# A change to a kernel

A Trainium2 kernel in raw Bass. Each change is traced through the code before it is run; then its result is given, and at the end why.

## The inputs

The reference program's inputs, by name, type and shape:

~~~text
x: float32 [128, 128, 128]
adj: float32 [128, 128]
L0_gnn_Wg0: float32 [128, 128]
L0_gnn_bg0: float32 [128]
L0_gnn_Wg1: float32 [128, 128]
L0_gnn_bg1: float32 [128]
L0_gnn_Wih: float32 [4, 512, 128]
L0_gnn_Whh: float32 [4, 512, 128]
L0_gnn_bih: float32 [4, 512]
L0_gnn_bhh: float32 [4, 512]
L1_gnn_W: float32 [128, 384]
L2_gnn_W1: float32 [256, 128]
L2_gnn_b1: float32 [256]
L2_gnn_g1: float32 [256]
L2_gnn_be1: float32 [256]
L2_gnn_W2: float32 [128, 256]
L2_gnn_b2: float32 [128]
L2_gnn_g2: float32 [128]
L2_gnn_be2: float32 [128]
L3_gnn_W: float32 [3, 128, 128]
L3_gnn_bias: float32 [128]
~~~

## The kernel

This version passes the check below. Parts that the changes do not touch are left out, as marked.

~~~python
from contextlib import ExitStack
import concourse.bass as bass
from concourse import mybir
ALU = mybir.AluOpType
ACT = mybir.ActivationFunctionType
AX = mybir.AxisListType
F32 = mybir.dt.float32
F32R = mybir.dt.float32r
BF16 = mybir.dt.bfloat16
P = 128
EPS = 1e-5
MASKED = -1e30
LANES = 3
LB = 8
LC = LB * P
HALF = LC // 2
GB = 4
GC = GB * P
# ... lines 19 to 161 left out
def wait_if(eng, sem, value):
    if not (isinstance(value, int) and value <= 0):
        eng.wait_ge(sem, value)
def gnn_stack(nc, x_sbd, adj, adjT, Wg0, bg0, Wg1, bg1, WihT, WhhT, bih, bhh, Wqkv, W1T, b1, g1, be1,
              W2T, b2, g2, be2, W3, bias3, out_tbd):
    B = x_sbd.shape[1]
    UNITS = B // LB
    GROUPS = B // GB
# ... lines 170 to 179 left out
        for at, (what, n, unit) in enumerate(order):
            do(at, what, n, unit, unit % LANES, unit // LANES)
    def groups(eng, order, do, pairs=2):
        for head in range(2 * pairs):
            for what, part, late in order:
                if head >= late:
                    do(what, part, head - late, (head - late) % 2)
        with eng.Fori(pairs, GROUPS // 2) as i:
            for head in range(2):
                for what, part, late in order:
                    do(what, part, i * 2 + (head - late), (head - late) % 2)
        for head in range(GROUPS, GROUPS + max(late for _, _, late in order)):
# ... lines 192 to 197 stand in the diff
            return ctx.enter_context(nc.sbuf_tensor(name, [P, cols], dt))
        def sem(name):
            return ctx.enter_context(nc.semaphore(name))
        def lane_sems(name):
            return [sem(f"{name}_{s}") for s in range(LANES)]
        banks = ctx.enter_context(nc.psum_tensor("banks", [P, 8, 512], F32))
        xs_all = sb("x_all", B * P)
        consts = sb("consts", 1024)
        mask = sb("mask", GC, BF16)
        ident_bf = sb("ident_bf", P, BF16)
        class Area:
            def __init__(self, whole, at=0):
                self.whole, self.at = whole, at
            def take(self, cols):
                self.at += cols
                assert self.at <= self.whole.shape[1], (self.at, self.whole.shape)
                return self.whole[:, self.at - cols:self.at]
        def pair(pool, cols):
            return (pool.take(cols), pool.take(cols))
        def cut(hl, a, b):
            return (hl[0][:, a:b], hl[1][:, a:b])
        c = Area(consts)
# ... lines 220 to 223 left out
        minus_half = c.take(2 * LB)
        bn_cols = c.take(16)
        bn_work = c.take(32)
# ... lines 227 to 233 stand in the diff
        early = ExitStack()
        r = Area(early.enter_context(nc.sbuf_tensor("early_rounded", [P, LANES * 4 * LC + 2 * (7 * 4 + 3) * P + 4 * P],
                                                    F32R)))
        order = list(range(1, LANES)) + [0]
        mid_h = {lane: (pair(r, LC), pair(r, LC)) for lane in order}
# ... lines 239 to 241 left out
        wih_r = pair(r, SKIPS * 4 * P)
        whh_r = pair(r, (SKIPS - 1) * 4 * P)
# ... lines 244 to 247 left out
        x_in = [f.take(LC) for _ in range(LANES)]
        h_f = [f.take(LC) for _ in range(LANES)]
        gate_all = [f.take(4 * HALF) for _ in range(LANES)]
        gate_f = [[g[:, j * HALF:(j + 1) * HALF] for j in range(4)] for g in gate_all]
        cell_f = [f.take(HALF) for _ in range(LANES)]
        hs_f = [g[O] for g in gate_f]
        w = Area(xs_all)
        raw = {"ih": w.take(SKIPS * 4 * P), "hh": w.take((SKIPS - 1) * 4 * P), "g0": w.take(P), "g1": w.take(P),
               "adjT": w.take(P), "qkv": w.take(3 * P), "adj": w.take(P), "bg0": w.take(P),
# ... lines 257 to 276 stand in the diff
        kd_r = [pair(rm, HEADS * GC) for _ in range(2)]
        fm = Area(mid.enter_context(nc.sbuf_tensor("attention_scratch", [P, 18 * GC], F32)))
        xg = fm.take(GC)
        prob = [fm.take(HEADS * P) for _ in range(GB)]
        probT = [fm.take(HEADS * P) for _ in range(GB)]
        vals = [fm.take(GB * HEADS * VW) for _ in range(2)]
# ... lines 283 to 299 stand in the diff
        ident_zero, ident_one = sem("ident_zero"), sem("ident_one")
        weights_hi, weights_lo = sem("weights_hi"), sem("weights_lo")
# ... lines 302 to 318 left out
        variances, rstds = lane_sems("variances"), lane_sems("rstds")
        x1_kept = lane_sems("x1_kept")
        def mm3(pe, out, wt, mv, start=True, stop=True):
            pe.matmul(out, wt[0], mv[0], start=start, stop=False)
            pe.matmul(out, wt[1], mv[0], start=False, stop=False)
            return pe.matmul(out, wt[0], mv[1], start=False, stop=stop)
        def each_batch(ap):
            return ap.unsqueeze(1).broadcast_to([P, LB // 2, P])
        def f32(ap):
            return ap.bitcast(F32)
        def by_batch(ap, n):
            return ap.rearrange("q (b t) -> q b t", b=n)
# ... lines 331 to 338 left out
        def windows(ap, step):
            p, t, half, nw, _ = step
# ... lines 341 to 358 left out
        def ln_cols(s, nb):
            t = small[s]
            st = t[:, 0:6 * nb].rearrange("q (b k) -> q b k", k=6)
            rest = [t[:, 6 * LB + j * LB:6 * LB + j * LB + nb] for j in range(6)]
            return st, rest
        def ln_statistics(dve, y, s, nb, work, base, done, negate=False):
            st, (d, m2, q, mean, var, _) = ln_cols(s, nb)
            for b in range(nb):
                ins = nc.vector.bn_stats(st[:, b, :], y[:, b * P:(b + 1) * P])
            ins.then_inc(work, 1)
            dve.wait_ge(work, base + 1)
            nc.vector.tensor_tensor(d, st[:, :, 1], st[:, :, 4], ALU.subtract)
            nc.vector.scalar_tensor_tensor(out=m2, in0=st[:, :, 2], scalar=P * EPS, in1=st[:, :, 5],
                                           op0=ALU.add, op1=ALU.add).then_inc(work, 1)
            dve.wait_ge(work, base + 2)
            nc.vector.scalar_tensor_tensor(out=q, in0=d, scalar=0.25, in1=d, op0=ALU.mult, op1=ALU.mult)
            nc.vector.scalar_tensor_tensor(out=mean, in0=d, scalar=-0.5 if negate else 0.5, in1=st[:, :, 4],
                                           op0=ALU.mult, op1=ALU.subtract if negate else ALU.add).then_inc(work, 1)
            dve.wait_ge(work, base + 3)
            nc.vector.scalar_tensor_tensor(out=var, in0=m2, scalar=1.0 / P, in1=q,
                                           op0=ALU.mult, op1=ALU.add).then_inc(done, 1)
        def ln_moments(pool, s, nb, work, base, done):
# ... lines 381 to 383 left out
            nc.gpsimd.tensor_tensor(m2, st[:, :, 2], st[:, :, 5], ALU.add).then_inc(work, 1)
            pool.wait_ge(work, base + 2)
            nc.gpsimd.tensor_tensor(half, d, minus_half[:, 0:nb], ALU.mult)
            nc.gpsimd.tensor_scalar(m2, m2, 1.0 / P, EPS, ALU.mult, ALU.add).then_inc(work, 1)
            pool.wait_ge(work, base + 3)
            nc.gpsimd.tensor_tensor(q, half, half, ALU.mult)
            nc.gpsimd.tensor_tensor(mean, st[:, :, 4], half, ALU.subtract).then_inc(work, 1)
            pool.wait_ge(work, base + 4)
            nc.gpsimd.tensor_tensor(var, m2, q, ALU.add).then_inc(done, 1)
        def ln_sums(y, s, nb):
            st, _ = ln_cols(s, nb)
            for b in range(nb):
                ins = nc.vector.bn_stats(st[:, b, :], y[:, b * P:(b + 1) * P])
            return ins
        def ln_rstd(s, nb):
            _, (_, _, _, _, var, rstd) = ln_cols(s, nb)
            return nc.gpsimd.tensor_tensor(rstd, var, minus_half[:, 0:nb], ALU.pow)
        def ln_apply(dst, y, s, nb):
            _, (_, _, _, mean, _, rstd) = ln_cols(s, nb)
            for b in range(nb):
# ... lines 404 to 409 stand in the diff
        v_sums, v_kept, v_ones, k_zeros, k0_zeros = (sem("v_sums"), sem("v_kept"), sem("v_ones"), sem("k_zeros"),
                                                    sem("k0_zeros"))
        scores, row_max, shifted, exps = sem("scores"), sem("row_max"), sem("shifted"), sem("exps")
        prob_turned, probT_kept, attended = sem("prob_turned"), sem("probT_kept"), sem("attended")
        y_sums = sem("y_sums")
# ... lines 415 to 421 stand in the diff
        late_hi, late_lo = sem("late_hi"), sem("late_lo")
        x2_hi, x2_lo, agg_sums, agg_kept, agg_hi, agg_lo = (sem("x2_hi"), sem("x2_lo"), sem("agg_sums"),
                                                            sem("agg_kept"), sem("agg_hi"), sem("agg_lo"))
        w1_sums, bn1_done = sem("w1_sums"), sem("bn1_done")
# ... lines 426 to 437 stand in the diff
        def key_block(ap, h):
            return ap.rearrange("q (b h j) -> q b h j", b=GB, h=HEADS)[h * DH:(h + 1) * DH, :, h, :]
        def xcols(g, n=GC):
            if isinstance(g, int):
# ... lines 442 to 447 left out
        def _(sp):
            def load(dst, src, sem=weights_in):
                sp.dma_start(dst, src).then_inc(sem, 16)
# ... lines 451 to 456 left out
            def do(at_event, what, n, unit, lane, rr):
                if what == "load":
                    wait_if(sp, norm_work[lane], rr * 5 - 3)
                    sp.dma_start(by_batch(x_in[lane], LB), x_sbd[:, batches_of(unit), :])\
                      .then_inc(x_loaded[lane], 16)
            cycles(ORDER, do)
            for lane in range(1, LANES):
                sp.wait_ge(x1_kept[lane], units_of(lane))
            for dst, src in ((raw2["w1"], W1T), (raw2["w2"], W2T), (raw2["w3"], W3), (nadj, adj), (nadjT, adjT)):
                sp.dma_start(dst, src).then_inc(late_weights_in, 16)
            sp.dma_start(out_bias, bias3.unsqueeze(1)).then_inc(late_weights_in, 16)
            for j, v in enumerate((b1, g1, be1)):
                sp.dma_start(bn_cols[:, 2 * j:2 * j + 2], v).then_inc(late_weights_in, 16)
            for j, v in enumerate((b2, g2, be2)):
                sp.dma_start(bn_cols[:, 6 + j:7 + j], v.unsqueeze(1)).then_inc(late_weights_in, 16)
            def rows(g):
                return slice(g * GB, g * GB + GB) if isinstance(g, int) else bass.ds(g * GB, GB)
            def put_away(g):
                sp.wait_ge(x2_kept, g + 1)
                sp.dma_start(x2_away[:, rows(g), :], by_batch(x2_f, GB)).then_inc(x2_stored, 16)
            put_away(0)
            with sp.Fori(1, GROUPS) as g:
                put_away(g)
            def fetch(g, u):
# ... lines 481 to 487 stand in the diff
                sp.dma_start(out_tbd[:, rows(g), :], by_batch(o_f[u], GB)).then_inc(out_stored[u], 16)
            for g in range(3):
                fetch(g, g % 2)
            with sp.Fori(0, GROUPS // 2 - 2) as i:
                for u in range(2):
                    fetch(i * 2 + (u + 3), (u + 1) % 2)
                    put(i * 2 + u, u)
            fetch(GROUPS - 1, 1)
            for g in range(GROUPS - 4, GROUPS):
                put(g, g % 2)
            for u in range(2):
                sp.wait_ge(out_stored[u], 16 * (GROUPS // 2))
        LATE = 5 + 1 + 6
        @block.gpsimd
        def _(pool):
            nc.gpsimd.memset(ident, 0.0).then_inc(ident_zero, 1)
            nc.gpsimd.memset(minus_half, -0.5).then_inc(pow_ready, 1)
# ... lines 505 to 510 left out
            for n, (name, (hi, lo)) in enumerate(splits[:3]):
                pool.wait_ge(weights_hi, n + 1)
                nc.gpsimd.tensor_tensor(lo, raw[name], f32(hi), ALU.subtract).then_inc(weights_lo, 1)
            pool.wait_ge(pow_ready, 1)
            ORDER = order_of(POOL_ORDER)
            def do(at_event, what, n, unit, lane, rr):
                if what == "split":
                    pool.wait_ge(x_hi[lane], rr + 1)
                    nc.gpsimd.tensor_tensor(x_r[lane][1], x_in[lane], f32(x_r[lane][0]), ALU.subtract)\
                      .then_inc(x_lo[lane], 1)
                if what == "cast":
                    src, dst, view = state_parts(n, lane)
                    pool.wait_ge(states[lane], rr * NSTEP + n + 1)
                    nc.gpsimd.tensor_copy(view(dst[0]), view(src)).then_inc(states_hi[lane], 1)
                if what == "statistics":
                    pool.wait_ge(variances[lane], rr + 1)
                    ln_rstd(lane, LB).then_inc(rstds[lane], 1)
# ... lines 528 to 534 left out
            def do(what, part, g, place):
                if what == "copy":
                    wait_if(pool, x_turned, g)
                    nc.gpsimd.tensor_copy(xg, xcols(g)).then_inc(xg_copied, 1)
                    if isinstance(g, int) and g == 0:
                        prepare()
                    if isinstance(g, int) and g == 1:
                        split_late_weights()
                if what == "rstd":
                    ln_moments(pool, 0, GB, att_work, g * ATT_WORK + 2, var2)
                    pool.wait_ge(var2, g + 1)
                    ln_rstd(0, GB).then_inc(rstd2, 1)
                if what == "add":
                    pool.wait_ge(att_work, g * ATT_WORK + 2)
                    nc.gpsimd.tensor_tensor(y_f, y_f, xcols(g), ALU.add).then_inc(y_sums, 1)
                if what == "x2_low":
                    pool.wait_ge(x2_hi, g + 1)
                    nc.gpsimd.tensor_tensor(x2_r[1], x2_f, f32(x2_r[0]), ALU.subtract).then_inc(x2_lo, 1)
# ... lines 553 to 560 left out
            def split_late_weights():
                for n, (name, (hi, lo)) in enumerate(splits2):
                    pool.wait_ge(late_hi, n + 1)
                    nc.gpsimd.tensor_tensor(lo, raw2[name], f32(hi), ALU.subtract).then_inc(late_lo, 1)
            groups(pool, [("add", 0, 3), ("rstd", 0, 3), ("copy", 0, 0), ("x2_low", 0, 3)], do, pairs=3)
            pool.wait_ge(bn_var, 1)
            nc.gpsimd.tensor_tensor(bn_work[:, 8:10], bn_work[:, 6:8], minus_half[:, 0:2], ALU.pow)\
              .then_inc(bn_rstd, 1)
            pool.wait_ge(bn_var, 2)
# ... lines 570 to 590 stand in the diff
                return nc.scalar.activation(dst, src, ACT.Copy)
            for dst, src in ((raw["ih"], WihT), (raw["hh"], WhhT), (bias_parts[:, 0:SKIPS * 4], bih),
                             (bias_parts[:, SKIPS * 4:2 * SKIPS * 4], bhh), (raw["qkv"], Wqkv), (raw["adj"], adj)):
                act.dma_start(dst, src).then_inc(lstm_weights_in, 16)
            act.wait_ge(weights_in, 16 * NCONV)
            for name, (hi, _) in splits[:3]:
                copy(hi, raw[name]).then_inc(weights_hi, 1)
            act.wait_ge(rows_zero, 1)
            for row in (0, 32, 64):
                copy(bias0_rows[row:row + 1, :], raw["bg0"][row:row + 1, :]).then_inc(rows_hi, 1)
            copy(bias1_rows, raw["bg1"]).then_inc(rows_hi, 1)
            act.wait_ge(rowsum_product, 1)
            copy(rowsum_rows, bank(0, 0)[:, 0:P]).then_inc(rows_hi, 1)
            act.wait_ge(lstm_weights_in, 16 * NLSTM)
            for name, (hi, _) in splits[3:]:
                copy(hi, raw[name]).then_inc(weights_hi, 1)
            act.wait_ge(consts_made, 1)
            ORDER = order_of(ACT_ORDER)
            def do(at_event, what, n, unit, lane, rr):
                if what == "split":
                    act.wait_ge(x_loaded[lane], rr * 16 + 16)
                    copy(x_r[lane][0], x_in[lane]).then_inc(x_hi[lane], 1)
                if what == "gcn":
                    for half in range(2):
                        cols = slice(half * HALF, (half + 1) * HALF)
                        at = 2 * n + half
                        act.wait_ge(gcn_sums[lane], rr * 8 + at + 1)
                        sums = bank(bank_set(what, n, unit), (0, 2, 0, 2)[n] + half)
                        if n == 0 or n == 2:
                            copy(mid_r[lane][0][:, cols], sums).then_inc(gcn_hi[lane], 1)
                        elif n == 1:
                            nc.scalar.activation(h_r[lane][0][:, cols], sums, ACT.Relu).then_inc(gcn_hi[lane], 1)
                        else:
                            nc.scalar.activation(time_major(h_r[lane][0][:, cols]), turned(sums), ACT.Relu)\
                              .then_inc(gcn_hi[lane], 1)
                if what == "gates":
                    step = STEPS[n]
                    cols = step_cols(step)
                    if n:
                        act.wait_ge(states[lane], rr * NSTEP + n)
                    for j, gate in enumerate(step[4]):
                        act.wait_ge(gate_sums[lane], rr * NGATE + gate_at[n] + j + 1)
                        at = (step[0] - 1) * 4 + gate
                        nc.scalar.activation(gate_f[lane][gate][:, 0:cols],
                                             bank(bank_set("lstm", n, unit), gate)[:, 0:cols],
                                             ACT.Tanh if gate == G else ACT.Sigmoid,
                                             bias=lstm_bias[:, at:at + 1]).then_inc(gates_open[lane], 1)
                if what == "tanh":
                    cols = step_cols(STEPS[n])
                    act.wait_ge(cells[lane], rr * NSTEP + n + 1)
                    nc.scalar.activation(gate_f[lane][G][:, 0:cols], cell_f[lane][:, 0:cols], ACT.Tanh)\
                      .then_inc(cell_tanh[lane], 1)
            cycles(ORDER, do)
            def do(what, part, g, place):
# ... lines 645 to 661 left out
                if what == "queries":
                    act.wait_ge(q_sums, g + 1)
                    wait_if(act, scores, g * GB)
                    nc.scalar.activation(q_r[0], banks[:, 5, :], ACT.Copy, scale=DH ** -0.5).then_inc(q_hi, 1)
# ... lines 666 to 668 left out
                if what == "probT":
                    act.wait_ge(prob_turned, g * GB + part + 1)
                    wait_if(act, attended, (g - 1) * GB + part + 1)
                    copy(probT[part], banks[:, 2 + part % 2, :]).then_inc(probT_kept, 1)
                if what == "attended":
                    act.wait_ge(attended, g * GB + GB)
                    for j in range(2):
                        copy(attT[j], banks[:, 6 + j, :]).then_inc(att_kept, 1)
                if what == "round":
                    act.wait_ge(x2_kept, g + 1)
                    wait_if(act, agg_sums, g)
                    copy(x2_r[0], x2_f).then_inc(x2_hi, 1)
                if what == "aggregated":
                    act.wait_ge(agg_sums, g + 1)
                    wait_if(act, w1_sums, g * 2)
                    copy(agg_r[0][0], banks[:, 4, :]).then_inc(agg_hi, 1)
                    copy(xcols(g), banks[:, 4, :]).then_inc(agg_kept, 1)
            groups(act, [("turned", 0, 2), ("exp", 2, 3), ("probT", 0, 3), ("keys", 0, 2), ("probT", 1, 3), ("probT", 2, 3), ("exp", 3, 3), ("queries", 0, 2), ("probT", 3, 3), ("round", 0, 4), ("attended", 0, 3), ("exp", 0, 2), ("exp", 1, 2), ("aggregated", 0, 4)], do, pairs=3)
            act.wait_ge(bn_work_done, 6)
            def hidden(i, u):
                g = i * 2 + u
                for m in range(2):
                    act.wait_ge(w1b_sums, g * 2 + m + 1)
                    wait_if(act, w2_sums, g - 1)
                    nc.scalar.activation(hid_f[u][m], banks[:, 2 * u + m, :], ACT.Relu, bias=bn_work[:, 14 + m:15 + m],
                                         scale=bn_work[:, 10 + m:11 + m]).then_inc(hid_kept, 1)
            def second_sums(i, u):
                g = i * 2 + u
                act.wait_ge(w2_sums, g + 1)
                copy(xcols(g), banks[:, 4 + u, :]).then_inc(z_kept, 1)
# ... lines 699 to 705 left out
            with act.Fori(1, GROUPS // 2 - 1) as i:
                hidden_pair(i)
            hidden(GROUPS // 2 - 1, 1)
            second_sums(GROUPS // 2 - 1, 0)
            second_sums(GROUPS // 2 - 1, 1)
            act.wait_ge(bn_work_done, 11)
            def do(what, part, g, place):
                if what == "scaled":
# ... lines 714 to 741 stand in the diff
            dve.wait_ge(ident_one, 1)
            nc.vector.tensor_tensor(lstm_bias, bias_parts[:, 0:4 * SKIPS], bias_parts[:, 4 * SKIPS:8 * SKIPS], ALU.add)
            nc.vector.tensor_copy(ident_bf[:, :], ident)
            for b in range(GB):
                ins = nc.vector.tensor_scalar(mask[:, b * P:(b + 1) * P], raw["adj"], 0.0, MASKED,
                                              ALU.is_equal, ALU.mult)
            ins.then_inc(consts_made, 1)
            for n, (name, (hi, lo)) in enumerate(splits[3:]):
                dve.wait_ge(weights_hi, n + 4)
                nc.vector.tensor_tensor(lo, raw[name], f32(hi), ALU.subtract).then_inc(lstm_weights_lo, 1)
# ... lines 752 to 755 left out
            for row, rows, whole in ((64, bias0_rows, raw["bg0"]), (32, bias1_rows, raw["bg1"]),
                                     (32, rowsum_rows, bank(0, 0)[:, 0:P])):
                nc.vector.tensor_tensor(rows[row:row + 1, :], whole[row:row + 1, :], f32(rows[row:row + 1, :]),
                                        ALU.subtract).then_inc(rows_made, 1)
            ORDER = order_of(DVE_ORDER)
            def do(at_event, what, n, unit, lane, rr):
                if what == "gcn":
                    for half in range(2):
# ... lines 764 to 766 left out
                        sums = bank(bank_set(what, n, unit), (0, 2, 0, 2)[n] + half)
                        if n == 0 or n == 2:
                            nc.vector.tensor_tensor(mid_r[lane][1][:, cols], sums, f32(mid_r[lane][0][:, cols]),
                                                    ALU.subtract).then_inc(gcn_lo[lane], 1)
                        elif n == 1:
                            nc.vector.scalar_tensor_tensor(out=h_r[lane][1][:, cols], in0=sums, scalar=0.0,
                                                           in1=f32(h_r[lane][0][:, cols]), op0=ALU.max,
                                                           op1=ALU.subtract).then_inc(gcn_lo[lane], 1)
                        else:
                            nc.vector.scalar_tensor_tensor(out=time_major(h_r[lane][1][:, cols]),
                                                           in0=turned(sums), scalar=0.0,
                                                           in1=f32(time_major(h_r[lane][0][:, cols])), op0=ALU.max,
                                                           op1=ALU.subtract).then_inc(gcn_lo[lane], 1)
                if what == "cell":
                    step = STEPS[n]
                    p, t, _, _, gates = step
# ... lines 783 to 787 left out
                    if t == 0:
                        nc.vector.tensor_tensor(cell, gi, gg, ALU.mult).then_inc(cells[lane], 1)
                    else:
# ... lines 791 to 793 left out
                        nc.vector.tensor_tensor(cell, gf, cell, ALU.mult).then_inc(cell_parts[lane], 1)
                        dve.wait_ge(cell_parts[lane], later + 1)
                        nc.vector.tensor_tensor(cell, cell, gi, ALU.add).then_inc(cells[lane], 1)
                if what == "hidden":
                    step = STEPS[n]
                    p, t, _, _, gates = step
# ... lines 800 to 802 left out
                    src, _, view = state_parts(n, lane)
# ... lines 804 to 844 left out
            def do(what, part, g, place):
# ... lines 846 to 848 left out
                if what == "keys":
                    dve.wait_ge(k_hi, g * HEADS + HEADS)
                    for h in range(HEADS):
                        hi, lo = (key_block(kd_r[place][j], h) for j in range(2))
# ... lines 853 to 915 left out
                nc.vector.tensor_tensor(raw2["hatT"], nadjT, banks[:, 0, 0:P], ALU.mult).then_inc(hat_turned, 1)
# ... lines 917 to 924 left out
            nc.vector.tensor_tensor(bn_work[:, 4:6], mv[:, :, 0], bn_cols[:, 0:2], ALU.add).then_inc(bn_work_done, 1)
            nc.vector.tensor_scalar(bn_work[:, 6:8], mv[:, :, 1], EPS, None, ALU.add).then_inc(bn_var, 1)
# ... lines 927 to 938 left out
            def agg_parts(i, u):
                g = i * 2 + u
                wait_if(dve, w1b_sums, (g - 2) * 2 + 2)
                nc.vector.tensor_copy(agg_r[u][0], xcols(g)).then_inc(aggb_hi, 1)
                dve.wait_ge(aggb_hi, g + 1)
                nc.vector.tensor_tensor(agg_r[u][1], xcols(g), f32(agg_r[u][0]), ALU.subtract).then_inc(aggb_lo, 1)
            def second_stats(i, u):
# ... lines 946 to 949 left out
                nc.vector.bn_stats(dst, xcols(g)).then_inc(bn2_done, 1)
# ... lines 951 to 964 left out
            dve.wait_ge(bn2_done, GROUPS)
# ... lines 966 to 969 left out
            nc.vector.tensor_scalar(bn_work[:, 6:7], bn_work[:, 1:2], EPS, None, ALU.add).then_inc(bn_var, 1)
            dve.wait_ge(bn_work_done, 8)
            nc.vector.tensor_tensor(bn_work[:, 12:13], bn_cols[:, 6:7], bn_work[:, 4:5], ALU.subtract)\
              .then_inc(bn_work_done, 1)
            dve.wait_ge(bn_rstd, 2)
            dve.wait_ge(hid_kept, 2 * GROUPS)
            nc.vector.tensor_tensor(bn_work[:, 10:11], bn_work[:, 8:9], bn_cols[:, 7:8], ALU.mult)\
              .then_inc(bn_work_done, 1)
# ... lines 978 to 1008 stand in the diff
                if event < 2:
                    return
# ... lines 1011 to 1026 left out
            def do(at_event, what, n, unit, lane, rr):
# ... lines 1028 to 1051 left out
                if what == "lstm":
                    step = STEPS[n]
                    p, t, _, _, gates = step
# ... lines 1055 to 1087 left out
            ATTENTION = [("score", 1, 1), ("first", 1, 4), ("score", 2, 1), ("aggregate", 0, 3), ("attended", 0, 2), ("values", 0, 1), ("turn", 0, 0), ("probT", 0, 1), ("score", 3, 1), ("keys", 0, 0), ("first", 0, 3), ("attend", 0, 1), ("probT", 1, 1), ("probT", 2, 1), ("queries", 0, 0), ("attend", 1, 1), ("probT", 3, 1), ("attend", 2, 1), ("attend", 3, 1), ("score", 0, 0)]
# ... lines 1089 to 1091 left out
            def bank_free(what, part, g):
                at = [v[0:2] for v in ATTENTION].index((what, part))
                behind = ATTENTION[at][2]
                for _ in range(8 * len(ATTENTION)):
# ... lines 1096 to 1098 left out
                    user, half, late = ATTENTION[at]
# ... lines 1100 to 1106 left out
            def do(what, part, g, place):
# ... lines 1108 to 1169 left out
                if what == "aggregate":
                    if isinstance(g, int) and g == 0:
                        pe.wait_ge(late_lo, len(splits2))
# ... lines 1173 to 1177 left out
                if what == "first":
                    pe.wait_ge(agg_lo, g + 1)
                    bank_free(what, part, g)
                    mm3(pe, banks[:, 5, :], cut(w1_r, part * P, (part + 1) * P), agg_r[0]).then_inc(w1_sums, 1)
            groups(pe, ATTENTION, do, pairs=3)
            pe.wait_ge(bn1_done, 2 * GROUPS)
            def first_again(i, u):
                g = i * 2 + u
                pe.wait_ge(aggb_lo, g + 1)
                for m in range(2):
                    wait_if(pe, hid_kept, (g - 2) * 2 + m + 1)
                    mm3(pe, banks[:, 2 * u + m, :], cut(w1_r, m * P, (m + 1) * P), agg_r[u]).then_inc(w1b_sums, 1)
# ... lines 1190 to 1211 left out
            pe.wait_ge(bn2_done, GROUPS)
            pe.wait_ge(z_kept, GROUPS)
# ... lines 1214 to 1243 stand in the diff
           L1_gnn_W, L2_gnn_W1, L2_gnn_b1, L2_gnn_g1, L2_gnn_be1, L2_gnn_W2, L2_gnn_b2, L2_gnn_g2, L2_gnn_be2,
           L3_gnn_W, L3_gnn_bias):
# ... lines 1246 to 1276 left out
~~~

## The check

Each version is built for the chip and then run in the instruction-level simulator with its race detector on. The run must end, and the outputs must be finite and agree with the reference within bounds. A version can fail by a data race, a semaphore race, a deadlock, NaN or inf, wrong values, a read of memory that it has not written, or a refusal by the build. The simulator fills memory that was never written with NaN and refuses most reads of bytes that still belong to an earlier tile.

## Change 1, to the kernel above

~~~diff
--- before.py
+++ after.py
@@ -192,6 +192,19 @@
             for what, part, late in order:
                 if late > head - GROUPS:
                     do(what, part, head - late, (head - late) % 2)
+    def late_groups(eng, order, do):
+        def head_of(head, at):
+            for what, part, late in order:
+                if not isinstance(head, int) or 0 <= head - late < GROUPS:
+                    do(what, part, head - late, (at - late) % 4)
+        warm = 8
+        for head in range(warm):
+            head_of(head, head)
+        with eng.Fori(warm // 4, GROUPS // 4) as i:
+            for at in range(4):
+                head_of(i * 4 + at, at)
+        for head in range(GROUPS, GROUPS + max(late for _, _, late in order)):
+            head_of(head, head)
     ctx = ExitStack()
     with ctx:
         def sb(name, cols, dt=F32):
@@ -227,7 +240,7 @@
         small = [c.take(6 * LB + 6 * LB) for _ in range(LANES)]
         rden = c.take(GB * HEADS)
         maxes = c.take(GB * HEADS)
-        shift_cols = c.take(GB)
+        shift_cols = c.take(2 * GB)
         hat_work = c.take(8)
         ones_sq = c.take(P)
         wqkv_r = pair(Area(sb("wqkv_rounded", 2 * 3 * P, F32R)), 3 * P)
@@ -257,20 +270,19 @@
                "bg1": w.take(P)}
         splits = [("adjT", adjT_r), ("g0", wg0_r), ("g1", wg1_r), ("ih", wih_r), ("hh", whh_r), ("qkv", wqkv_r)]
         early.close()
-        kept_r = Area(sb("kept_rounded", 6 * GC + 2 * 9 * P, F32R))
-        w1_r, w3_r = pair(kept_r, 2 * P), pair(kept_r, 3 * P)
-        hatT_r, adjk_r = pair(kept_r, P), pair(kept_r, 3 * P)
+        kept_r = Area(sb("kept_rounded", 6 * GC + 2 * 3 * P, F32R))
+        w1_r = pair(kept_r, 2 * P)
+        hatT_r = pair(kept_r, P)
         assert kept_r.whole.shape[1] + 14 * P <= (LANES - 1) * 4 * LC
         kept = Area(sb("kept_scratch", 14 * P + GROUPS * 18))
         raw2 = {"w1": kept.take(2 * P), "w2": kept.take(2 * P), "w3": kept.take(3 * P), "hatT": kept.take(P),
                 "adjk": kept.take(3 * P)}
         nadj, nadjT, diag = kept.take(P), kept.take(P), kept.take(P)
-        splits2 = [("w1", w1_r), ("w3", w3_r), ("hatT", hatT_r), ("adjk", adjk_r)]
+        splits2 = [("w1", w1_r), ("hatT", hatT_r)]
         bn1_stats = kept.take(GROUPS * 2 * 6)
         bn2_stats = kept.take(GROUPS * 6)
         x2_r = pair(kept_r, GC)
         agg_r = [pair(kept_r, GC) for _ in range(2)]
-        x3_r = agg_r
         mid = ExitStack()
         rm = Area(mid.enter_context(nc.sbuf_tensor("attention_rounded", [P, 20 * GC], F32R)))
         xT_r, q_r = pair(rm, GC), pair(rm, GC)
@@ -283,17 +295,16 @@
         attT = [fm.take(GC) for _ in range(2)]
         y_f, x2_f = fm.take(GC), fm.take(GC)
         mid.close()
-        r2 = Area(sb("late_rounded", 6 * GC, F32R))
-        mix_r = pair(r2, GB * 3 * P)
-        f3 = Area(sb("late_scratch", 14 * GC))
-        hid_f = [[f3.take(GC) for _ in range(2)] for _ in range(2)]
-        z_f = f3.take(GC)
-        y3 = f3.take(GC)
-        x3_f = [f3.take(GC) for _ in range(2)]
-        y4 = f3.take(GC)
-        oT_f = f3.take(GC)
+        f3 = Area(sb("late_scratch", 21 * GC))
+        mix_f = [f3.take(GB * 3 * P) for _ in range(2)]
+        z_f, oT_f = f3.take(GC), f3.take(GC)
+        y3 = [f3.take(GC) for _ in range(2)]
+        y4 = [f3.take(GC) for _ in range(2)]
+        x3_f = [f3.take(GC) for _ in range(4)]
         o_f = [f3.take(GC) for _ in range(2)]
         x2_back = [f3.take(GC) for _ in range(2)]
+        hid_f = [[y3[u], y4[u]] for u in range(2)]
+        late_small = f3.take(2 * 12 * 2 * GB)
         x2_away = nc.dram_tensor("x2_away", [P, B, P], F32, kind="Internal").ap()
         weights_in, lstm_weights_in, lstm_weights_lo = sem("weights_in"), sem("lstm_weights_in"), sem("lstm_weights_lo")
         late_weights_in = sem("late_weights_in")
@@ -404,6 +415,10 @@
                 ins = nc.vector.tensor_scalar(dst[:, b * P:(b + 1) * P], y[:, b * P:(b + 1) * P],
                                               mean[:, b:b + 1], rstd[:, b:b + 1], ALU.subtract, ALU.mult)
             return ins
+        def late_cols(u):
+            t = late_small[:, u * 24 * GB:(u + 1) * 24 * GB]
+            st = t[:, 0:12 * GB].rearrange("q (b k) -> q b k", k=6)
+            return [st] + [t[:, (12 + 2 * j) * GB:(14 + 2 * j) * GB] for j in range(5)]
         xg_copied, x_turned, xT_hi, xT_lo = sem("xg_copied"), sem("x_turned"), sem("xT_hi"), sem("xT_lo")
         k_sums, k_hi, k_lo, q_sums, q_hi, q_lo = (sem("k_sums"), sem("k_hi"), sem("k_lo"), sem("q_sums"),
                                                   sem("q_hi"), sem("q_lo"))
@@ -415,7 +430,6 @@
         att_kept, att_turned = sem("att_kept"), sem("att_turned")
         att_work, var2, rstd2, x2_kept = sem("att_work"), sem("var2"), sem("rstd2"), sem("x2_kept")
         ATT_WORK = 6
-        LN_WORK = 4
         hat_work_done, hat_pow, hat_product, hat_turned = (sem("hat_work_done"), sem("hat_pow"),
                                                            sem("hat_product"), sem("hat_turned"))
         adjk_made = sem("adjk_made")
@@ -426,12 +440,10 @@
         bn_work_done, bn_var, bn_rstd = sem("bn_work_done"), sem("bn_var"), sem("bn_rstd")
         aggb_hi, aggb_lo, w1b_sums, hid_kept = sem("aggb_hi"), sem("aggb_lo"), sem("w1b_sums"), sem("hid_kept")
         w2_sums, z_kept, bn2_done = sem("w2_sums"), sem("z_kept"), sem("bn2_done")
-        z_scaled, z_turned, ln3_work, var3, rstd3, x3_kept = (sem("z_scaled"), sem("z_turned"), sem("ln3_work"),
-                                                              sem("var3"), sem("rstd3"), sem("x3_kept"))
-        x3_hi, x3_lo, mixed, mixed_hi, mixed_lo = (sem("x3_hi"), sem("x3_lo"), sem("mixed"), sem("mixed_hi"),
-                                                   sem("mixed_lo"))
+        z_scaled, z_turned, y3_made, y4_made = sem("z_scaled"), sem("z_turned"), sem("y3_made"), sem("y4_made")
+        late_work, late_var, late_rstd, shift4 = sem("late_work"), sem("late_var"), sem("late_rstd"), sem("shift4")
+        x3_kept, mixed, mixes_kept = sem("x3_kept"), sem("mixed"), sem("mixes_kept")
         w3_sums, w3_kept, o_turned = sem("w3_sums"), sem("w3_kept"), sem("o_turned")
-        ln4_work, var4, rstd4, shift4 = sem("ln4_work"), sem("var4"), sem("rstd4"), sem("shift4")
         x2_stored, x2_loaded = sem("x2_stored"), [sem(f"x2_loaded_{u}") for u in range(2)]
         out_ready, out_stored = sem("out_ready"), [sem(f"out_stored_{u}") for u in range(2)]
         NCONV, NLSTM = 5, 6
@@ -481,7 +493,7 @@
                 if isinstance(g, int) and g == 0:
                     sp.wait_ge(x2_stored, 16 * GROUPS)
                     sp.wait_ge(bn1_done, 2 * GROUPS)
-                wait_if(sp, ln3_work, (g - 2) * LN_WORK + 1)
+                wait_if(sp, y3_made, g - 1)
                 sp.dma_start(by_batch(x2_back[u], GB), x2_away[:, rows(g), :]).then_inc(x2_loaded[u], 16)
             def put(g, u):
                 sp.wait_ge(out_ready, g + 1)
@@ -570,21 +582,27 @@
             nc.gpsimd.tensor_tensor(bn_work[:, 8:9], bn_work[:, 6:7], minus_half[:, 0:1], ALU.pow)\
               .then_inc(bn_rstd, 1)
             def do(what, part, g, place):
-                if what == "third":
-                    pool.wait_ge(var3, g + 1)
-                    ln_rstd(0, GB).then_inc(rstd3, 1)
-                if what == "third_low":
-                    pool.wait_ge(x3_hi, g + 1)
-                    nc.gpsimd.tensor_tensor(x3_r[place][1], x3_f[place], f32(x3_r[place][0]), ALU.subtract)\
-                      .then_inc(x3_lo, 1)
-                if what == "fourth":
-                    pool.wait_ge(var4, g + 1)
-                    wait_if(pool, out_ready, g)
-                    ln_rstd(1, GB).then_inc(rstd4, 1)
-                    pool.wait_ge(rstd4, g + 1)
-                    _, (_, _, _, mean, _, rstd) = ln_cols(1, GB)
-                    nc.gpsimd.tensor_tensor(shift_cols, mean, rstd, ALU.mult).then_inc(shift4, 1)
-            groups(pool, [("third", 0, 0), ("fourth", 0, 2), ("third_low", 0, 0)], do, pairs=3)
+                pool.wait_ge(late_var, g + 1)
+                wait_if(pool, out_ready, g - 5)
+                wait_if(pool, x3_kept, g - 1)
+                _, _, _, mean, var, rstd = late_cols(place % 2)
+                lo = GB if isinstance(g, int) and g >= GROUPS else 0
+                hi = GB if isinstance(g, int) and g < 4 else 2 * GB
+                nc.gpsimd.tensor_tensor(rstd[:, lo:hi], var[:, lo:hi], minus_half[:, lo:hi], ALU.pow)\
+                  .then_inc(late_rstd, 1)
+                pool.wait_ge(late_rstd, g + 1)
+                if hi == GB:
+                    nc.gpsimd.memset(shift_cols[:, (place % 2) * GB:(place % 2) * GB + GB], 0.0).then_inc(shift4, 1)
+                else:
+                    nc.gpsimd.tensor_tensor(shift_cols[:, (place % 2) * GB:(place % 2) * GB + GB],
+                                            mean[:, GB:2 * GB], rstd[:, GB:2 * GB], ALU.mult).then_inc(shift4, 1)
+            for head in range(8):
+                do("rstds", 0, head, head % 4)
+            with pool.Fori(2, GROUPS // 4) as i:
+                for at in range(4):
+                    do("rstds", 0, i * 4 + at, at)
+            for head in range(GROUPS, GROUPS + 4):
+                do("rstds", 0, head, head % 4)
         @block.scalar
         def _(act):
             def copy(dst, src):
@@ -714,28 +732,27 @@
                     wait_if(act, z_turned, g)
                     nc.scalar.activation(z_f, xcols(g), ACT.Identity, bias=bn_work[:, 14:15],
                                          scale=bn_work[:, 10:11]).then_inc(z_scaled, 1)
-                if what == "x3":
-                    act.wait_ge(x3_kept, g + 1)
-                    wait_if(act, mixed, (g - 1) * GB)
-                    copy(x3_r[place][0], x3_f[place]).then_inc(x3_hi, 1)
                 if what == "mixed":
                     act.wait_ge(mixed, g * GB + part + 1)
-                    wait_if(act, w3_sums, g)
+                    wait_if(act, w3_sums, g - 1)
                     at = part * 3 * P
-                    copy(mix_r[0][:, at:at + 3 * P], banks[:, 2 + part, 0:3 * P]).then_inc(mixed_hi, 1)
+                    copy(mix_f[place % 2][:, at:at + 3 * P], banks[:, 2 + part, 0:3 * P]).then_inc(mixes_kept, 1)
                 if what == "sums":
                     act.wait_ge(w3_sums, g + 1)
                     wait_if(act, o_turned, g)
                     nc.scalar.activation(oT_f, banks[:, 1, :], ACT.Identity, bias=out_bias).then_inc(w3_kept, 1)
                 if what == "norm":
-                    act.wait_ge(shift4, g + 1)
-                    wait_if(act, out_stored[place], (g - place) * 8)
-                    _, (_, _, _, _, _, rstd) = ln_cols(1, GB)
+                    act.wait_ge(shift4, g + 5)
+                    wait_if(act, out_stored[place % 2], (g - place % 2) * 8)
+                    _, _, _, _, _, rstd = late_cols(place % 2)
                     for b in range(GB):
-                        ins = nc.scalar.activation(o_f[place][:, b * P:(b + 1) * P], y4[:, b * P:(b + 1) * P],
-                                                   ACT.Identity, bias=shift_cols[:, b:b + 1], scale=rstd[:, b:b + 1])
+                        at = (place % 2) * GB + b
+                        ins = nc.scalar.activation(o_f[place % 2][:, b * P:(b + 1) * P],
+                                                   y4[place % 2][:, b * P:(b + 1) * P], ACT.Identity,
+                                                   bias=shift_cols[:, at:at + 1], scale=rstd[:, GB + b:GB + b + 1])
                     ins.then_inc(out_ready, 1)
-            groups(act, [("x3", 0, 2), ("sums", 0, 3), ("scaled", 0, 0), ("mixed", 0, 2), ("mixed", 1, 2), ("mixed", 2, 2), ("mixed", 3, 2), ("norm", 0, 3)], do, pairs=3)
+            late_groups(act, [("norm", 0, 5), ("sums", 0, 4), ("scaled", 0, 0), ("mixed", 0, 3), ("mixed", 1, 3), ("mixed", 2, 3),
+                              ("mixed", 3, 3)], do)
         @block.vector
         def _(dve):
             dve.wait_ge(lstm_weights_in, 16 * NLSTM)
@@ -978,31 +995,75 @@
             dve.wait_ge(bn_work_done, 10)
             nc.vector.scalar_tensor_tensor(out=bn_work[:, 14:15], in0=bn_work[:, 12:13], scalar=bn_work[:, 10:11],
                                            in1=bn_cols[:, 8:9], op0=ALU.mult, op1=ALU.add).then_inc(bn_work_done, 1)
-            def do(what, part, g, place):
-                if what == "third":
-                    dve.wait_ge(z_turned, g + 1)
-                    wait_if(dve, x3_kept, g)
-                    dve.wait_ge(x2_loaded[place], (g - place) * 8 + 16)
-                    nc.vector.tensor_tensor(y3, banks[:, 0, :], x2_back[place], ALU.add).then_inc(ln3_work, 1)
-                    dve.wait_ge(ln3_work, g * LN_WORK + 1)
-                    ln_statistics(dve, y3, 0, GB, ln3_work, g * LN_WORK + 1, var3)
-                if what == "third_norm":
-                    dve.wait_ge(rstd3, g + 1)
-                    wait_if(dve, x3_lo, g - 1)
-                    wait_if(dve, ln4_work, (g - 2) * LN_WORK + 1)
-                    ln_apply(x3_f[place], y3, 0, GB).then_inc(x3_kept, 1)
-                if what == "mixed":
-                    at = part * 3 * P
-                    dve.wait_ge(mixed_hi, g * GB + part + 1)
-                    nc.vector.tensor_tensor(mix_r[1][:, at:at + 3 * P], banks[:, 2 + part, 0:3 * P],
-                                            f32(mix_r[0][:, at:at + 3 * P]), ALU.subtract).then_inc(mixed_lo, 1)
-                if what == "fourth":
-                    dve.wait_ge(o_turned, g + 1)
-                    wait_if(dve, out_ready, g)
-                    nc.vector.tensor_tensor(y4, banks[:, 6, :], x3_f[place], ALU.add).then_inc(ln4_work, 1)
-                    dve.wait_ge(ln4_work, g * LN_WORK + 1)
-                    ln_statistics(dve, y4, 1, GB, ln4_work, g * LN_WORK + 1, var4, negate=True)
-            groups(dve, [("third_norm", 0, 2), ("third", 0, 1), ("fourth", 0, 3), ("mixed", 0, 2), ("mixed", 1, 2), ("mixed", 2, 2), ("mixed", 3, 2)], do, pairs=3)
+            def statistics(k, third, fourth, place):
+                st, d, m2, mean, var, _ = late_cols(place % 2)
+                lo, hi = (0 if third else GB), (2 * GB if fourth else GB)
+                d, m2, mean, var = (col[:, lo:hi] for col in (d, m2, mean, var))
+                st = st[:, lo:hi, :]
+                dve.wait_ge(late_work, k * 3 + 1)
+                nc.vector.tensor_tensor(d, st[:, :, 1], st[:, :, 4], ALU.subtract)
+                nc.vector.scalar_tensor_tensor(out=m2, in0=st[:, :, 2], scalar=P * EPS, in1=st[:, :, 5],
+                                               op0=ALU.add, op1=ALU.add).then_inc(late_work, 1)
+                dve.wait_ge(late_work, k * 3 + 2)
+                nc.vector.scalar_tensor_tensor(out=var, in0=d, scalar=0.25, in1=d, op0=ALU.mult, op1=ALU.mult)
+                if third:
+                    nc.vector.scalar_tensor_tensor(out=mean[:, 0:GB], in0=d[:, 0:GB], scalar=0.5, in1=st[:, 0:GB, 4],
+                                                   op0=ALU.mult, op1=ALU.add)
+                if fourth:
+                    nc.vector.scalar_tensor_tensor(out=mean[:, -GB:], in0=d[:, -GB:], scalar=-0.5,
+                                                   in1=st[:, -GB:, 4], op0=ALU.mult, op1=ALU.subtract)
+                nc.vector.tensor_scalar(m2, m2, 1.0 / P, None, ALU.mult).then_inc(late_work, 1)
+                dve.wait_ge(late_work, k * 3 + 3)
+                nc.vector.tensor_tensor(var, m2, var, ALU.add).then_inc(late_var, 1)
+            def add_third(g, place):
+                st = late_cols(place % 2)[0]
+                dve.wait_ge(z_turned, g + 1)
+                wait_if(dve, late_rstd, g - 1)
+                wait_if(dve, x3_kept, g - 1)
+                dve.wait_ge(x2_loaded[place % 2], (g - place % 2) * 8 + 16)
+                nc.vector.tensor_tensor(y3[place % 2], banks[:, 0, :], x2_back[place % 2], ALU.add)\
+                  .then_inc(y3_made, 1)
+                dve.wait_ge(y3_made, g + 1)
+                for b in range(GB):
+                    ins = nc.vector.bn_stats(st[:, b, :], y3[place % 2][:, b * P:(b + 1) * P])
+                return ins
+            def add_fourth(g, place):
+                st = late_cols(place % 2)[0]
+                dve.wait_ge(o_turned, g + 1)
+                wait_if(dve, out_ready, g - 1)
+                nc.vector.tensor_tensor(y4[place % 2], banks[:, 6, :], x3_f[place], ALU.add).then_inc(y4_made, 1)
+                dve.wait_ge(y4_made, g + 1)
+                for b in range(GB):
+                    ins = nc.vector.bn_stats(st[:, GB + b, :], y4[place % 2][:, b * P:(b + 1) * P])
+                return ins
+            def norm_third(g, place):
+                _, _, _, mean, _, rstd = late_cols(place % 2)
+                dve.wait_ge(late_rstd, g + 1)
+                wait_if(dve, y4_made, g - 3)
+                wait_if(dve, mixed, (g - 3) * GB)
+                for b in range(GB):
+                    ins = nc.vector.tensor_scalar(x3_f[place][:, b * P:(b + 1) * P],
+                                                  y3[place % 2][:, b * P:(b + 1) * P], mean[:, b:b + 1],
+                                                  rstd[:, b:b + 1], ALU.subtract, ALU.mult)
+                ins.then_inc(x3_kept, 1)
+            def late_round(k, at):
+                third = not isinstance(k, int) or k < GROUPS
+                fourth = not isinstance(k, int) or k >= 4
+                if fourth:
+                    ins = add_fourth(k - 4, at)
+                if third:
+                    ins = add_third(k, at)
+                ins.then_inc(late_work, 1)
+                if not isinstance(k, int) or 1 <= k <= GROUPS:
+                    norm_third(k - 1, (at - 1) % 4)
+                statistics(k, third, fourth, at)
+            for k in range(8):
+                late_round(k, k % 4)
+            with dve.Fori(2, GROUPS // 4) as i:
+                for at in range(4):
+                    late_round(i * 4 + at, at)
+            for k in range(GROUPS, GROUPS + 4):
+                late_round(k, k % 4)
         @block.tensor
         def _(pe):
             def banks_free(event):
@@ -1214,30 +1275,31 @@
             def do(what, part, g, place):
                 if what == "turn":
                     pe.wait_ge(z_scaled, g + 1)
-                    wait_if(pe, ln3_work, (g - 1) * LN_WORK + 1)
+                    wait_if(pe, y3_made, g)
                     for b in range(GB):
                         ins = pe.transpose(banks[:, 0, b * P:(b + 1) * P], z_f[:, b * P:(b + 1) * P], ident)
                     ins.then_inc(z_turned, 1)
                 if what == "mix":
-                    pe.wait_ge(x3_lo, g + 1)
-                    wait_if(pe, mixed_lo, (g - 1) * GB + part + 1)
-                    mm3(pe, banks[:, 2 + part, 0:3 * P], cut(x3_r[place], part * P, (part + 1) * P), adjk_r)\
-                        .then_inc(mixed, 1)
+                    pe.wait_ge(x3_kept, g + 1)
+                    wait_if(pe, mixes_kept, (g - 1) * GB + part + 1)
+                    pe.matmul(banks[:, 2 + part, 0:3 * P], x3_f[place][:, part * P:(part + 1) * P], raw2["adjk"],
+                              start=True, stop=True).then_inc(mixed, 1)
                 if what == "sums":
-                    pe.wait_ge(mixed_lo, g * GB + GB)
+                    pe.wait_ge(mixes_kept, g * GB + GB)
                     wait_if(pe, w3_kept, g)
+                    mixes = mix_f[place % 2].rearrange("q (b k t) -> q b k t", b=GB, k=3)
                     for k in range(3):
-                        mixes = [m.rearrange("q (b k t) -> q b k t", b=GB, k=3)[:, :, k, :] for m in mix_r]
-                        ins = mm3(pe, by_batch(banks[:, 1, :], GB), cut(w3_r, k * P, (k + 1) * P), mixes,
-                                  start=k == 0, stop=k == 2)
+                        ins = pe.matmul(by_batch(banks[:, 1, :], GB), raw2["w3"][:, k * P:(k + 1) * P],
+                                        mixes[:, :, k, :], start=k == 0, stop=k == 2)
                     ins.then_inc(w3_sums, 1)
                 if what == "back":
                     pe.wait_ge(w3_kept, g + 1)
-                    wait_if(pe, ln4_work, (g - 1) * LN_WORK + 1)
+                    wait_if(pe, y4_made, g)
                     for b in range(GB):
                         ins = pe.transpose(banks[:, 6, b * P:(b + 1) * P], oT_f[:, b * P:(b + 1) * P], ident)
                     ins.then_inc(o_turned, 1)
-            groups(pe, [("mix", 2, 3), ("mix", 3, 3), ("sums", 0, 3), ("back", 0, 3), ("mix", 0, 2), ("turn", 0, 0), ("mix", 1, 2)], do, pairs=3)
+            late_groups(pe, [("sums", 0, 4), ("mix", 0, 3), ("mix", 1, 3), ("mix", 2, 3), ("mix", 3, 3), ("back", 0, 4),
+                             ("turn", 0, 0)], do)
 _INS = ['x', 'adj', 'adjT', 'Wg0', 'bg0', 'Wg1', 'bg1', 'WihT', 'WhhT', 'bih', 'bhh', 'Wqkv', 'W1T', 'b1', 'g1', 'be1',
         'W2T', 'b2', 'g2', 'be2', 'W3', 'bias3']
 def kernel(x, adj, L0_gnn_Wg0, L0_gnn_bg0, L0_gnn_Wg1, L0_gnn_bg1, L0_gnn_Wih, L0_gnn_Whh, L0_gnn_bih, L0_gnn_bhh,
~~~

### Trace

1. Diff in order.
- `late_groups`: heads 0..7 unrolled, `Fori(2, GROUPS // 4)`, tail heads; place is modulo 4.
- `shift_cols` grows to 2*GB columns.
- `kept_rounded` loses w3_r and adjk_r; `splits2` keeps w1 and hatT; `x3_r` goes.
- `late_rounded` goes; `late_scratch` is 21*GC, with mix_f x2, y3 x2, y4 x2, x3_f x4 and `late_small`; hid_f aliases y3/y4.
- `late_cols` is new, and so are y3_made, y4_made, late_work, late_var, late_rstd and mixes_kept.
- SP `fetch` waits on y3_made.
- Pool: one pow per round for both norms, then shift4; GROUPS+4 rounds.
- ACT: copies to mix_f, norm at late 5.
- DVE: `late_round` k = 0..GROUPS+3.
- PE: single F32 matmuls for mix and sums; banks 0, 1, 2-5 and 6.

2. Space and views. `late_scratch` takes 6 GC (mix_f), 2 (z_f, oT_f), 2+2 (y3, y4), 4 (x3_f), 2 (o_f) and 2 (x2_back), so 20 GC, plus late_small 2*12*2*4 = 192 columns, inside the 21st GC of 512. One u has 96 columns: st is 48 (8 batches of 6), then five fields of 8 from 48 to 88, so it fits. kept_rounded is 6*512 + 768 = 3840; its takes are 256*2 + 128*2 + 1024 + 2048 = 3840, exact. The assert reads 3840 + 1792 = 5632 <= 8192. The late arena, 43008 bytes, is smaller than the attention arena of 38 GC, 77824 bytes.

3. Are the new PE operands legal and written? `pe.matmul(banks[:, 2 + part, 0:3 * P], x3_f[place]..., raw2["adjk"], ...)` is F32 by F32 with 384 output columns, inside one 512-column bank. In the sums, k==0 starts and k==2 stops, over 512 columns of bank 1, with no other group there. raw2["w3"] comes from SP's late DMA. raw2["adjk"] is made by Pool in lines left out. PE waits `bn2_done, GROUPS` before this phase, which DVE increments late in its stream. The exact wait on the DMA and on adjk_made is not visible, nor is the ACT split loop over splits2; no guess is made there.

4. Do hid_f and y3/y4 collide? hid_f[u] is read by PE's second product. y3 is first written after z_turned 1, and PE's turns follow `pe.wait_ge(bn2_done, GROUPS)`, so all second products are already consumed.

5. Does late_work count correctly? Round k: the last bn_stats gives 3k+1, m2 gives 3k+2, scaled m2 gives 3k+3, and var increments late_var to k+1. At k=0 the waits are 1, 2, 3; at k=8 they are 25, 26, 27. In the tail k=GROUPS only add_fourth runs, `ins` is its bn_stats, and the same three counts hold. The ranges are lo:hi 0:4 for k<4, 0:8 in the middle and 4:8 from GROUPS. Pool's ranges agree, and minus_half has 16 columns.

6. Can DVE overwrite moments Pool still reads? Statistics(k) reuses the columns of k-2. Before it, norm_third(k-1) waits late_rstd >= k, the pow of k-1, which Pool issues after the shift product of k-2. That leans on Pool order alone, but add_fourth(k-4) also waits out_ready >= k-5. That norm, g=k-6, waited shift4 >= k-1, so the shift of k-2 had finished. For k<6 no shift product has yet used the columns (memset for rounds 0..3). No race shows here.

7. Data buffer reuse.
- x3_f (4 places): norm_third(g) waits y4_made >= g-3 and mixed >= (g-3)*4, covering both readers of g-4.
- mix_f (2 places): ACT waits w3_sums >= g-1, covering g-2.
- y4: DVE waits out_ready >= g-1.
- y3: read by norm_third(k-2) on DVE itself; add_third(k) waits x3_kept >= k-1, covering it.
- x2_back: fetch(g) waits y3_made >= g-1, the add of g-2.
- Bank 0: PE waits y3_made >= g. Bank 6: y4_made >= g. Banks 2-5: mixes_kept of g-1. Bank 1: w3_kept >= g.
- rstd and shift_cols: Pool g waits out_ready >= g-5 (ACT norm g-6) and x3_kept >= g-1 (norm_third g-2).

8. Does the steady round flow? Take k=8. DVE add_fourth(4) needs o_turned 5. PE head 8 runs sums(4) on ACT's mixed(4) from head 7, then mix(5), which needs x3_kept 6, given in DVE round 6. back(4) needs w3_kept 5 from ACT head 8, whose norm(3) needs shift4 8, from Pool round 7. Pool round 7 waits late_var 8, out_ready 2 and x3_kept 6. PE turn(8) needs z_scaled 9, later in ACT head 8, and y3_made 8 from round 7. No cycle.

9. Do the tail counts exist? The Pool lines are `for head in range(GROUPS, GROUPS + 4): do("rstds", 0, head, head % 4)`, and inside, `wait_if(pool, x3_kept, g - 1)` with no bound on g. The only increment of x3_kept is in norm_third, called under `if not isinstance(k, int) or 1 <= k <= GROUPS`. That gives k=1..7 (7), the Fori k=8..GROUPS-1 (GROUPS-8) and k=GROUPS (1): total GROUPS.
- g=GROUPS asks GROUPS-1: met.
- g=GROUPS+1 asks GROUPS: met by norm_third(GROUPS-1).
- g=GROUPS+2 asks GROUPS+1: no increment remains.
- g=GROUPS+3 would ask GROUPS+2.
`wait_if` skips only integers <= 0, so it emits this wait_ge. Pool stops at round GROUPS+2.

10. What hangs on it? shift4 has reached GROUPS+2. ACT norm g=GROUPS-2 waits shift4 >= g+5 = GROUPS+3, never given. out_ready stays at GROUPS-2, so SP's `put(GROUPS - 2, ...)` waits GROUPS-1 for ever. Could another bound rescue it? out_ready in the Pool tail asks at most GROUPS-2, and late_var reaches GROUPS+4, so both are satisfiable; x3_kept alone is short. The old `third` and `fourth` ran only for g < GROUPS, so the overrun is new.

11. Weighing. The x3_kept wait in Pool's last two rounds asks for more than DVE ever increments, on every schedule and for any GROUPS that enters these loops. The reuse distances show no race before it, the views fit, and the only open points are ordering lines left out. The forecast is that the run goes through nearly all the groups and then stops with Pool, ACT and SP waiting.

Verdict before the run: it deadlocks (chance of passing: 3 in 100).

### Result

The version deadlocked.

~~~text
DeadlockException: Deadlock detected!
simulate(): machine quiescent with 21 timeline(s) still parked — deadlock:
  core 0 I-13767: parked on SemWait { wait: SyncWait { sync_type: semaphore, id: 238, ant_name: Some("w3_kept"), wait_mode: sem_ge_imm, wait_value: Some(2), wait_reg: None }, receive_overhead_ns: 12 }
  core 0 I-14117: parked on SemWait { wait: SyncWait { sync_type: semaphore, id: 243, ant_name: Some("out_ready"), wait_mode: sem_ge_reg, wait_value: None, wait_reg: Some("SP_tmp_144") }, receive_overhead_ns: 0 }
  core 0 I-3530: parked on SemWait { wait: SyncWait { sync_type: semaphore, id: 233, ant_name: Some("shift4"), wait_mode: sem_ge_imm, wait_value: Some(5), wait_reg: None }, receive_overhead_ns: 8 }
  core 0 I-6852: parked on SemWait { wait: SyncWait { sync_type: semaphore, id: 241, ant_name: Some("x2_loaded_0"), wait_mode: sem_ge_imm, wait_value: Some(48), wait_reg: None }, receive_overhead_ns: 7 }
[cut]
~~~

## Trying a fix

The cut message shows DVE waiting for `x2_loaded_0` 48, which is `add_third(4)`. ACT's `norm` of group 0 waits for `shift4` 5, and PE's `back` of group 1 waits for `w3_kept` 2. SP waits for `out_ready` in its loop. There `put(0)` precedes `fetch(4)` and needs `norm(0)`. The change's `act.wait_ge(shift4, g + 5)` makes that need Pool round 4, so DVE round 4, so `fetch(4)`: a cycle. SP must issue `fetch(g + 4)` before `put(g)`. Reordering SP keeps the shared statistics. Separately, step 9's overrun remains: Pool rounds GROUPS+2 and GROUPS+3 ask more of `x3_kept` than its GROUPS increments. Those rounds write no third-norm columns, so the wait belongs only to rounds that can meet it.

~~~diff
--- before.py
+++ after.py
@@ -499,11 +499,10 @@
                 sp.wait_ge(out_ready, g + 1)
                 sp.dma_start(out_tbd[:, rows(g), :], by_batch(o_f[u], GB)).then_inc(out_stored[u], 16)
-            for g in range(3):
+            for g in range(4):
                 fetch(g, g % 2)
             with sp.Fori(0, GROUPS // 2 - 2) as i:
                 for u in range(2):
-                    fetch(i * 2 + (u + 3), (u + 1) % 2)
+                    fetch(i * 2 + (u + 4), u)
                     put(i * 2 + u, u)
-            fetch(GROUPS - 1, 1)
             for g in range(GROUPS - 4, GROUPS):
                 put(g, g % 2)
@@ -585,5 +584,6 @@
                 pool.wait_ge(late_var, g + 1)
                 wait_if(pool, out_ready, g - 5)
-                wait_if(pool, x3_kept, g - 1)
+                if not isinstance(g, int) or g <= GROUPS + 1:
+                    wait_if(pool, x3_kept, g - 1)
                 _, _, _, mean, var, rstd = late_cols(place % 2)
                 lo = GB if isinstance(g, int) and g >= GROUPS else 0
~~~

Fetches 0 to 3 and the loop's 4 to GROUPS-1 cover every group once, and the puts are unchanged. `fetch(g + 4)` waits only for `add_third(g + 2)`, which needs no `put(g)`, so the cycle opens and both x2_back buffers stay guarded. In the tail `out_ready` orders the fourth-norm columns. The remaining risk is a race or accuracy fault in the rewritten late phase, hidden so far, or one resting on left-out lines. Chance of passing: 80 in 100.

The patched version passed the check.

The pass confirms that issuing load g + 4 ahead of `put(g)` opens the cycle, and that with the guarded `x3_kept` wait the tail also ends. The patched version was not run on a chip. No run tested either hunk alone, so the guard rests on the arithmetic. The patch cures both faults and gives up no part of the change. It puts `fetch(g + 4)` ahead of `put(g)`, an order that the norm of group g already needed.

## Why change 1 failed

The rule comes from the code: each engine's waits are in program order. In the passing kernel, DVE's `fourth` of group 0 had only `third` of groups 0 to 2 before it, all fetched up front, so SP's lead of three was enough. A bounded tail also matters: a wait may not ask for more than its semaphore's increments. A chip would hang on the same waits (not run).

The trace in hindsight. The outcome was forecast from a wrong cause. Step 8 is false at "No cycle": in round 8 DVE also needs x2_loaded_0 at 80, from `fetch(8)`, which stands behind `put(4)`, which needs Pool round 8. Step 8 left SP's queue out. Step 11 is false at "goes through nearly all the groups": the norm of group 0 never ran.

Step 9 counts the increments and the tail's demands on x3_kept correctly. Steps 9 and 10 are false where they place the stop: late_var stays at 4, so Pool waits in round 4 and never reaches round GROUPS + 2. In that version, step 10's "both are satisfiable" and "x3_kept alone is short" therefore do not hold. The overrun is real in the code, but the first hang hid it; the patched version removes it with the guard `g <= GROUPS + 1`. Step 3 left the ordering of adjk and w3 on left-out lines; the patched version's run raised no complaint there.

To carry over. When a software pipeline is deepened so that output g waits on work of round g + n, check that the queue issuing both loads and stores issues load g + n before it waits for output g, from the first group on. Where extra tail rounds are added, check each wait in them against the total number of increments.
